# A change to a kernel

A Trainium2 kernel in Tile. Each change is traced through the code before it is run; then its result is given, and at the end why.

## The inputs

From the reference program:

~~~python
kernel_name = 'mk_cond_resid_d2_seqx_r2_6e4bb0'
_drawn_inputs = setup_inputs
def setup_inputs(seed: int=0):
    np.random.seed(seed)
    _w = jnp.asarray
    def _rec_inputs():
        import jax
        import jax.numpy as jnp
        _rk = jax.random.key(seed)
        x = -1.528e-05 + 0.9999 * jax.random.normal(jax.random.fold_in(_rk, 1), (128, 128, 512), jnp.float32)
        _lenS = 128 - jax.random.randint(jax.random.fold_in(_rk, 7), (128,), 0, max(1, 128 // 4) + 1, jnp.int32)
        _lenS2 = 128 - jax.random.randint(jax.random.fold_in(_rk, 8), (128,), 0, max(1, 128 // 4) + 1, jnp.int32)
        cond_1024 = -0.00608245 + 1.00131 * jax.random.normal(jax.random.fold_in(_rk, 11), (128, 512), jnp.float32)
        return (x, cond_1024)
    x, cond_1024 = _rec_inputs()
    def _L0_cond_setup():
        import jax, jax.numpy as jnp
        import numpy as np
        LATENT = 512
        key = jax.random.key(seed)
        k1, k2, k3, k4 = jax.random.split(key, 4)
        B, T, D = (64, 256, LATENT)
        h_t = jax.random.normal(k1, (B, D), dtype=jnp.float32)
        z = jax.random.normal(k2, (B, T, D), dtype=jnp.float32)
        bound = 1.0 / np.sqrt(2 * D)
        W = jax.random.uniform(k3, (D, 2 * D), minval=-bound, maxval=bound, dtype=jnp.float32)
        b = jax.random.uniform(k4, (D,), minval=-bound, maxval=bound, dtype=jnp.float32)
        alpha = jnp.full((D,), 0.1, dtype=jnp.float32)
        return {'h_t': h_t, 'z': z, 'W': W, 'b': b, 'alpha': alpha}
    _L0_cond_all = _L0_cond_setup()
    _L0_cond_in = {k: v for k, v in _L0_cond_all.items() if k in ('W', 'b', 'alpha')}
    del _L0_cond_all
    def _L1_cond_setup():
        import jax, jax.numpy as jnp
        import numpy as np
        N, T, D, H = (64, 256, 512, 512)
        key = jax.random.key(seed)
        k1, k2, k3, k4 = jax.random.split(key, 4)
        x = jax.random.normal(k1, (N, T, D), dtype=jnp.float32)
        h0 = jax.random.normal(k2, (N, H), dtype=jnp.float32)
        Wx = jax.random.normal(k3, (D, H), dtype=jnp.float32) / jnp.sqrt(jnp.float32(D))
        Wh = jax.random.normal(k4, (H, H), dtype=jnp.float32) / jnp.sqrt(jnp.float32(H))
        b = jnp.zeros((H,), dtype=jnp.float32)
        return {'x': x, 'h0': h0, 'Wx': Wx, 'Wh': Wh, 'b': b}
    _L1_cond_all = _L1_cond_setup()
    _L1_cond_in = {k: v for k, v in _L1_cond_all.items() if k in ('Wx', 'Wh', 'b')}
    del _L1_cond_all
    return {'x': x, 'cond_1024': cond_1024, 'L0_cond_W': _L0_cond_in['W'], 'L0_cond_b': _L0_cond_in['b'], 'L0_cond_alpha': _L0_cond_in['alpha'], 'L1_cond_Wx': _L1_cond_in['Wx'], 'L1_cond_Wh': _L1_cond_in['Wh'], 'L1_cond_b': _L1_cond_in['b']}
def setup_inputs(seed=0):
    import zlib
    import numpy as np
    out = dict(_drawn_inputs(seed))
    spreads = {'L0_cond_alpha': (0.10000000149011612, 0.6), 'L1_cond_b': (0.0, 0.1)}
    factors = {'L0_cond_b': 26.719}
    for name, (base, spread) in spreads.items():
        noise = np.random.default_rng([zlib.crc32(name.encode()), seed]).standard_normal(out[name].shape)
        drawn = base * np.exp(spread * noise) if base else spread * noise
        out[name] = jnp.asarray(drawn.astype(out[name].dtype))
    for name, factor in factors.items():
        out[name] = (out[name] * factor).astype(out[name].dtype)
    return out
~~~

## The kernel

This version passes the check below. Lines that stand in the diff are not repeated here, as marked.

~~~python
from contextlib import ExitStack
import concourse.bass as bass
import concourse.tile as tile
from concourse import mybir
from concourse._compat import with_exitstack
F32 = mybir.dt.float32
AF = mybir.ActivationFunctionType
ALU = mybir.AluOpType
@with_exitstack
def kernel_body(
    ctx: ExitStack,
    tc: tile.TileContext,
    x: bass.AP,
    cond: bass.AP,
    w0: bass.AP,
    b0: bass.AP,
    alpha: bass.AP,
    wx1: bass.AP,
    wh1: bass.AP,
    b1: bass.AP,
    out: bass.AP,
):
    nc = tc.nc
    N, T, D = x.shape
    P = 128
    C = D // P
    Q = 4
    S = 32
    G = 4
    H = G // 2
    NG = T // G
    AHEAD = 2 * G
    LAG = 2 * G + 1
    assert N == P and D == Q * C * S and T % G == 0
    const = ctx.enter_context(tc.tile_pool(name="const", bufs=1))
    xpool = ctx.enter_context(tc.tile_pool(name="xpool", bufs=5))
    opool = ctx.enter_context(tc.tile_pool(name="opool", bufs=3))
    tpool = ctx.enter_context(tc.tile_pool(name="tpool", bufs=5))
# ... lines 39 to 50 stand in the diff
        if t < 2 * G:
            return {
                2: [(0, 1, OUTER[6:])], 3: [(0, 2, OUTER[:2])], 4: [(0, 2, OUTER[2:4])],
                5: [(0, 2, OUTER[4:6])], 6: [(0, 2, OUTER[6:]), (1, 0, OUTER[:1])], 7: [(1, 0, OUTER[1:4])],
            }.get(t, [])
        if g == NG - 1:
            said = (
                [(1, g - 2, OUTER[4:])], [(1, g - 1, OUTER[:2])],
                [(1, g - 1, OUTER[2:4])], [(1, g - 1, OUTER[4:])],
            )[k]
        elif t >= T:
            said = [(1, NG - 1, (OUTER[0:1], OUTER[1:2], OUTER[2:3], OUTER[3:5], OUTER[5:])[t - T])] if t < T + 5 else []
        else:
            said = (
                [(1, g - 2, OUTER[4:])], [(0, g + 1, OUTER[:4])],
                [(0, g + 1, OUTER[4:])], [(1, g - 1, OUTER[:4])],
            )[k]
        return [x for x in said if 0 <= x[1] < NG]
    start, clock = [], 26.0
    for t in range(T + LAG + 4):
        start.append(clock)
# ... lines 72 to 78 stand in the diff
    o_view = out.rearrange("(a i) t (q r) -> t q i a r", i=S, q=Q)
    both = (nc.sync, nc.scalar)
    def load_x(t, engines=(nc.sync,)):
        x_in[t] = xpool.tile([P, C, P], F32, tag="x", name=f"x_{t}")
        for q in range(Q):
            engines[q % len(engines)].dma_start(out=x_in[t][q * S : (q + 1) * S], in_=x_view[t, q])
    def store(t, o):
        for q in range(Q):
            engine = both[q % 2] if t == T - 1 else nc.sync
            engine.dma_start(out=o_view[t, q], in_=o[q * S : (q + 1) * S])
    w_in = {}
    def load_w0(h, name):
        view = w0.rearrange("(a i) (h q r) -> h q i a r", i=S, h=2, q=Q)[h]
        tile_ = tpool.tile([P, C, G, P], F32, tag="T", name=f"{name}_in")
        w_in[name] = tile_.rearrange("p a m r -> p (a m) r")
        for q in range(Q):
            both[q % 2].dma_start(out=w_in[name][q * S : (q + 1) * S], in_=view[q])
    def load_w1(w, name):
        view = w.rearrange("(q c j) n -> q j c n", q=Q, c=C)
        tile_ = tpool.tile([P, C, G, P], F32, tag="T", name=f"{name}_in")
        w_in[name] = tile_.rearrange("p c m r -> p c (m r)")
        for q in range(Q):
            nc.sync.dma_start(out=w_in[name][q * S : (q + 1) * S], in_=view[q])
    rows = const.tile([S, 3, S], F32, tag="rows", name="rows")
# ... lines 103 to 109 stand in the diff
        for i, v in enumerate((b0, alpha, b1)):
            nc.gpsimd.dma_start(
                out=rows[: Q * C, i], in_=v.rearrange("(a j) -> a j", j=S)
            )
        cond_view = cond.rearrange("(a i) (q r) -> q i a r", i=S, q=Q)
        for q in range(Q):
            nc.gpsimd.dma_start(out=cond_in[q * S : (q + 1) * S], in_=cond_view[q])
    def small_vectors():
        nc.vector.transpose(turned, rows)
        for q in range(Q):
            nc.vector.tensor_copy(
                per_feature[q * S : (q + 1) * S], turned[:, :, q * C : (q + 1) * C]
            )
        nc.vector.tensor_scalar(leak, per_feature[:, 1], -1.0, 1.0, ALU.mult, ALU.add)
    def from_natural(dst, src):
        nc.vector.transpose(
            dst.rearrange("p c (a i) -> p c a i", i=S), src.rearrange("p a (c j) -> p c a j", j=S)
        )
    def to_natural(dst, src):
        nc.vector.transpose(
            dst.rearrange("p a (c j) -> p c a j", j=S), src.rearrange("p c (a i) -> p c a i", i=S)
        )
    def transpose_w0(w_T, name, kc):
        nc.vector.transpose(
            w_T[:, kc].rearrange("p m (q i) -> p m q i", i=S),
            w_in[name].rearrange("p (q m) (c j) -> p c m q j", q=Q, j=S)[:, kc],
        )
    def permute_w1(w_P, name, kc):
        nc.scalar.copy(
            w_P[:, kc].rearrange("p m (q j) -> p m q j", q=Q),
            w_in[name][:, kc].rearrange("p (q m j) -> p m q j", q=Q, m=C),
        )
    PAIRS = {
        "left": {1: (0, 0), 2: (0, 1), 4: (1, 1)}, "right": {1: (0, 0), 2: (1, 0), 3: (1, 1)},
# ... lines 144 to 157 stand in the diff
            6: (lambda: b(1, 1), lambda: out(0)),
            7: (lambda: b(1, 1), lambda: b(0, 1)),
# ... lines 160 to 250 stand in the diff
            for m in range(2):
                for c in range(C):
                    nc.tensor.matmul(
# ... lines 254 to 378 stand in the diff
            order = [(c, m) for c in range(C) for m in range(C)]
            if t > 0:
                order.sort(key=lambda p: (p[1] // 2, p[0], p[1]))
            for c, m in order:
                nc.tensor.matmul(
# ... lines 384 to 392 stand in the diff
        if k == 0:
            ring[g] = tpool.tile([P, C, G, P], F32, tag="T", name=f"T_{g}")
        from_natural(ring[g][:, :, k, :], x_in.pop(t))
    def at_of(t):
        g, k = divmod(t, G)
# ... lines 398 to 404 stand in the diff
            f = 2 * i + m
            nc.scalar.activation(
                gate[:, m], gate[:, m], AF.Sigmoid, bias=per_feature[:, 0, f : f + 1]
            )
    def mix0(t, i):
        gate = L0.state.pop((t, i))
        nc.vector.tensor_tensor(gate, gate, at_of(t)[:, two[i]], ALU.mult)
# ... lines 412 to 433 stand in the diff
        store(t, o)
    at(0.0, load_small)
    at(0.1, load_w0, 1, "wz")
    at(0.2, load_x, 0, both)
    for n, t in enumerate((4, 5, 6, 7)):
        at(0.3 + 0.01 * n, load_x, t, (both[t % 2],))
    at(0.4, load_w0, 0, "wh0")
    at(0.5, load_x, 1)
    at(12.5, small_vectors)
    at(9.5, prepare_x, 0)
    at(9.51, load_x, 2)
    for kc in range(C):
        at(10.0 + 0.6 * kc, transpose_w0, L0.w, "wz", kc)
    at(11.9, L0.input_product, 0)
    for t, time in ((4, 12.6), (5, 13.3), (6, 14.7), (7, 15.4)):
        at(time, prepare_x, t)
# ... lines 450 to 456 stand in the diff
    for kc in range(C):
        at(18.9 + 0.6 * kc, transpose_w0, L0.wh, "wh0", kc)
    at(start[0] + 1.0, prepare_x, 1)
    at(start[0] + 1.01, load_x, 3)
    at(start[0] + 1.02, load_w1, wx1, "wx")
    at(start[0] + 1.03, load_w1, wh1, "wh1")
    at(start[1] + 1.0, prepare_x, 2)
    at(start[2] + 1.0, prepare_x, 3)
    for kc in range(C):
# ... lines 466 to 474 stand in the diff
        if AHEAD <= t + AHEAD < T:
            at((now, start[0] + 2.0, start[0] + 3.0, start[1] + 3.0)[t] if t < G else now + 0.01, load_x, t + AHEAD)
        if t < T:
            for i in range(2):
                end = now + STATE * (1 + i) / 2
                at(now + STATE * i / 2, L0.state_product, t, i, h0)
# ... lines 481 to 489 stand in the diff
            now += STATE
        u = t - LAG
        if u >= 0:
            for i in range(2):
                end = now + STATE * (1 + i) / 2
# ... lines 495 to 538 stand in the diff
_INS = [
    "x", "cond_1024", "L0_cond_W", "L0_cond_b", "L0_cond_alpha",
    "L1_cond_Wx", "L1_cond_Wh", "L1_cond_b",
]
_OUTS = [((128, 128, 512), "float32")]
def kernel(**inputs):
    import numpy as _np
    import concourse.bacc as _bacc
    import concourse.tile as _tile
    from concourse import mybir as _mybir
    from concourse.bass_utils import run_bass_kernel_spmd as _run
    nc = _bacc.Bacc("TRN2", target_bir_lowering=False, num_devices=1)
    arrays, args = {}, []
    for name in _INS:
        a = _np.ascontiguousarray(inputs[name])
        arrays[f"in_{name}_dram"] = a
        args.append(nc.dram_tensor(f"in_{name}_dram", a.shape, _mybir.dt.from_np(a.dtype), kind="ExternalInput").ap())
    for i, (shape, dtype) in enumerate(_OUTS):
        dt = _mybir.dt.from_np(_np.dtype(dtype))
        args.append(nc.dram_tensor(f"out_{i}_dram", shape, dt, kind="ExternalOutput").ap())
    with _tile.TileContext(nc) as tc:
        kernel_body(tc, *args)
    r = _run(nc, [arrays], core_ids=[0])
    got = tuple(r.results[0][f"out_{i}_dram"] for i in range(len(_OUTS)))
    return got[0]
~~~

## The check

Each version is built for the chip and then run in the instruction-level simulator with its race detector on. The run must end, and the outputs must be finite and agree with the reference within bounds. A version can fail by a data race, a semaphore race, a deadlock, NaN or inf, wrong values, a read of memory that it has not written, or a refusal by the build. The simulator fills memory that was never written with NaN and refuses most reads of bytes that still belong to an earlier tile. Tile gives a tile its slot at its first write; tiles of one tag take their slots in the order in which the code first writes them, while other ready work may be reordered; a deadlock over slots is found when the kernel is built. The race detector takes semaphore waits and drains, with what follows from them, as order. Queue order serves between TensorE's matmuls and transposes, except in the row-tile case below; on another engine it does not order a compute instruction's write after an earlier compute instruction's read, whatever the distance. It also counts as data races, when nothing orders them, two engines on one PSUM bank and 32-partition quadrant, reads included; two matmuls from different row tiles of one tiling mode into one bank and quadrant; and two Pool instructions in which different Q7 cores both read or both write the same 16 partitions, the cores being counted from each operand's start partition. A wait on an engine's compute instruction covers its earlier compute instructions. Most reads of SBUF or PSUM bytes last written under another tensor's name are refused, padding included.

## Change 1, to the kernel above

~~~diff
--- before.py
+++ after.py
@@ -39,12 +39,13 @@
     spool = ctx.enter_context(tc.tile_pool(name="spool", bufs=1))
     cpool = ctx.enter_context(tc.tile_pool(name="cpool", bufs=1))
     hpool = ctx.enter_context(tc.tile_pool(name="hpool", bufs=2))
-    work = ctx.enter_context(tc.tile_pool(name="work", bufs=2))
     psum = ctx.enter_context(tc.tile_pool(name="psum", bufs=1, space=bass.MemoryType.PSUM))
     plan = []
     def at(time, fn, *args):
         plan.append((time, len(plan), fn, args))
     STATE, PRODUCT, DEEP = 3.57, 1.73, 1.56
+    def cost(layer, g):
+        return PRODUCT if (layer, g) == ("a", 1) else DEEP
     OUTER = 1, 2, 6, 5, 7, 3, 4
     def shares(t):
         g, k = divmod(t, G)
@@ -72,7 +73,7 @@
         layers = (t < T) + (t >= LAG)
         busy = STATE * layers + (STATE + 0.6 if t < G - 1 else 0.0)
         for layer, g, which in shares(t):
-            busy += (DEEP if layer == 0 and g > 1 else PRODUCT) * len(which)
+            busy += cost("ab"[layer], g) * len(which)
         clock += max(busy, STATE + (3.0 if t < T else 0.7))
     x_in = {}
     x_view = x.rearrange("(a i) t (q r) -> t q i a r", i=S, q=Q)
@@ -103,7 +104,7 @@
     turned = const.tile([S, 3, S], F32, tag="turned", name="turned")
     per_feature = const.tile([P, 3, C], F32, tag="per_feature", name="per_feature")
     leak = const.tile([P, C], F32, tag="leak", name="leak")
-    cond_in = work.tile([P, C, P], F32, tag="s", name="cond_in")
+    cond_in = opool.tile([P, C, P], F32, tag="o", name="cond_in")
     condT = const.tile([P, C, P], F32, tag="condT", name="condT")
     def load_small():
         nc.gpsimd.memset(rows, 0.0)
@@ -144,14 +145,15 @@
     }
     SUM = {5: 0, 6: 1, 7: 2, 3: 3}
     COMBINATION = {5: 0, 6: 1, 7: 2, 4: 3}
+    INNER = 1, 2, 6, 3, 7, 4, 5
     def sums(eng, out, a, which):
         one, two, op = {
             5: (lambda: a(1, 0), lambda: a(1, 1), ALU.add),
-            6: (lambda: out(0), lambda: a(0, 0), ALU.subtract),
+            6: (lambda: out(5), lambda: a(0, 0), ALU.subtract),
             7: (lambda: a(0, 0), lambda: a(1, 0), ALU.subtract),
-            3: (lambda: a(0, 1), lambda: out(1), ALU.subtract),
+            3: (lambda: a(0, 1), lambda: out(6), ALU.subtract),
         }[which]
-        eng.tensor_tensor(out(SUM[which]), one(), two(), op)
+        eng.tensor_tensor(out(which), one(), two(), op)
     def combinations(eng, out, b, which):
         one, two = {
             5: (lambda: b(0, 1), lambda: b(0, 0)),
@@ -160,91 +162,159 @@
             4: (lambda: b(1, 0), lambda: out(1)),
         }[which]
         eng.tensor_tensor(out(COMBINATION[which]), one(), two(), ALU.subtract)
-    banks = {}
-    def bank(tag, name):
-        banks[tag] = psum.tile([P, 4, P], F32, tag=tag, name=f"{tag}_{name}")
+    sets = {}
+    shared = {}
+    def pair_of(which):
+        return "56" if which in (5, 6) else "73"
+    def buffer(key, kind, shape):
+        if (key, kind) not in shared:
+            shared[key, kind] = spool.tile(shape, F32, tag=kind, name=f"{kind}_{key[0]}_{key[1]}")
+        return shared[key, kind]
     class Layer:
-        X, V, V2 = "B0", "B1", "A1"
-        def __init__(self, name):
-            self.name = name
-            self.S, self.kept, self.pre, self.state = {}, {}, {}, {}
+        def __init__(self, name, X, V):
+            self.name, self.X, self.V = name, X, V
+            self.kept, self.parts, self.state = {}, {}, {}
             self.w = const.tile([P, C, C, P], F32, tag=f"w{name}", name=f"w{name}")
             self.wh = const.tile([P, C, C, P], F32, tag=f"wh{name}", name=f"wh{name}")
             self.wc = const.tile([P, 4, 2, 2, P], F32, tag=f"wc{name}", name=f"wc{name}")
+            self.raw = const.tile([P, 3, 4, P], F32, tag=f"wr{name}", name=f"wr{name}")
+            self.nested = const.tile([P, 4, 4, P], F32, tag=f"wn{name}", name=f"wn{name}")
         def block(self, k, n):
             return self.w[:, 2 * k : 2 * k + 2, 2 * n : 2 * n + 2, :]
         def combine_weights(self, which, eng):
             combinations(eng, lambda j: self.wc[:, j], self.block, which)
+        def combine_raw(self, which, eng):
+            w = self.w.rearrange("p (k a) (n b) f -> p a b k n f", a=2, b=2)
+            combinations(eng, lambda j: self.raw[:, 0, j], lambda a, b: w[:, a, b, 0, 0], which)
+            combinations(eng, lambda j: self.raw[:, 1:3, j], lambda a, b: w[:, a, b, 1], which)
+        def combine_nested(self, which, eng):
+            combinations(eng, lambda j: self.nested[:, :, j], lambda a, b: self.wc[:, :, a, b], which)
         def act(self, g, i, k):
             return ring[g][:, 2 * k : 2 * k + 2, H * i : H * i + H, :]
-        def add_up(self, g, which):
-            if which == 5:
-                self.S[g] = spool.tile(
-                    [P, 4, 2, H, P], F32, tag=f"s{self.name}", name=f"s{self.name}_{g}"
+        def sum_of(self, g, which):
+            return buffer((self.name, g), "S" + pair_of(which), [P, 2, 2, H, P])[:, SUM[which] % 2]
+        def add_up(self, g, which, eng):
+            sums(eng, lambda j: self.sum_of(g, j), lambda i, k: self.act(g, i, k), which)
+        def add_up_raw(self, g, row, which, eng):
+            x = ring[g].rearrange("p (k a) (i b) n -> p b a i k n", a=2, b=2)
+            if row == 0:
+                out = buffer((self.name, g), "R12", [P, 2, 4, P])
+                sums(eng, lambda j: out[:, :, SUM[j]], lambda b, a: x[:, b, a, 0], which)
+            else:
+                out = buffer((self.name, g), "R4", [P, 4, P])
+                sums(eng, lambda j: out[:, SUM[j]], lambda b, a: x[:, b, a, 1, 1], which)
+        def add_up_nested(self, g, pair, which, eng):
+            S = shared[(self.name, g), "S" + pair]
+            out = buffer((self.name, g), "N" + pair, [P, 2, 4, P])
+            sums(eng, lambda j: out[:, :, SUM[j]], lambda b, a: S[:, :, a, b], which)
+        def left(self, g, outer, i=None):
+            if outer in SUM:
+                if i is None:
+                    return self.sum_of(g, outer)
+                if i in SUM:
+                    return shared[(self.name, g), "N" + pair_of(outer)][:, SUM[outer] % 2, SUM[i]]
+                b, a = PAIRS["left"][i]
+                return self.sum_of(g, outer)[:, a, b]
+            row, col = PAIRS["left"][outer]
+            if i is None:
+                return self.act(g, row, col)
+            if i in SUM:
+                r = shared[(self.name, g), "R12" if row == 0 else "R4"]
+                return r[:, col, SUM[i]] if row == 0 else r[:, SUM[i]]
+            b, a = PAIRS["left"][i]
+            return ring[g][:, 2 * col + a, 2 * row + b]
+        def right(self, outer, i=None):
+            if outer in COMBINATION:
+                o = COMBINATION[outer]
+                if i is None:
+                    return self.wc[:, o]
+                if i in COMBINATION:
+                    return self.nested[:, o, COMBINATION[i]]
+                return self.wc[(slice(None), o) + PAIRS["right"][i]]
+            k, n = PAIRS["right"][outer]
+            if i is None:
+                return self.block(k, n)
+            if i in COMBINATION:
+                return self.raw[:, k + n, COMBINATION[i]]
+            a, b = PAIRS["right"][i]
+            return self.w[:, 2 * k + a, 2 * n + b]
+        def multiply(self, g, outer, tag, first):
+            if first:
+                sets[tag] = psum.tile([P, 8, P], F32, tag=tag, name=f"{tag}_{self.name}_{g}_{outer}")
+            if (self.name, g) == ("a", 1):
+                ps = sets[tag][:, 0:4].rearrange("p (m h) b -> p m (h b)", m=2)
+                a, w = self.left(g, outer), self.right(outer)
+                for m in range(2):
+                    for c in range(2):
+                        nc.tensor.matmul(
+                            ps[:, m], w[:, c, m, :], a[:, c],
+                            start=first and m == 0 and c == 0, stop=c == 1, skip_group_check=True,
+                        )
+                return
+            for n, i in enumerate(INNER):
+                nc.tensor.matmul(
+                    sets[tag][:, n], self.right(outer, i), self.left(g, outer, i),
+                    start=first and n % 4 == 0, stop=True, skip_group_check=True,
                 )
-            sums(nc.gpsimd, lambda j: self.S[g][:, j], lambda i, k: self.act(g, i, k), which)
-        def left(self, g, i):
-            return self.S[g][:, SUM[i]] if i in SUM else self.act(g, *PAIRS["left"][i])
-        def right(self, i):
-            return self.wc[:, COMBINATION[i]] if i in COMBINATION else self.block(*PAIRS["right"][i])
-        def multiply(self, g, i, tag, first):
-            if first:
-                bank(tag, f"{self.name}_{g}_{i}")
-            ps = banks[tag].rearrange("p (m h) b -> p m (h b)", m=2)
-            a, w = self.left(g, i), self.right(i)
-            for m in range(2):
-                for c in range(2):
-                    nc.tensor.matmul(
-                        ps[:, m], w[:, c, m, :], a[:, c],
-                        start=first and m == 0 and c == 0, stop=c == 1, skip_group_check=True,
-                    )
-        def evacuate(self, dst, tag, half):
-            for m in range(2):
-                f = 2 * half + m
-                nc.scalar.activation(
-                    dst[:, 2 * m : 2 * m + 2], banks[tag][:, 2 * m : 2 * m + 2], AF.Identity,
-                    bias=per_feature[:, 2, f : f + 1],
+        def places(self, g):
+            return slice(0, 4 if (self.name, g) == ("a", 1) else 7)
+        def keep(self, g, i, tag):
+            self.kept[i] = spool.tile([P, 7, P], F32, tag=f"k_{i}", name=f"k{self.name}_{g}_{i}")
+            n = self.places(g)
+            nc.scalar.copy(self.kept[i][:, n], sets[tag][:, n])
+        def part(self, g, i, half):
+            if (g, i) not in self.parts:
+                name = "b" if g == 1 else self.name
+                self.parts[g, i] = cpool.tile(
+                    [P, 2, 7, P], F32, tag=f"c{name}_{i}", name=f"c{self.name}_{g}_{i}"
                 )
-        def keep(self, g, i, tag, half):
-            s = spool.tile([P, 4, P], F32, tag=f"k{self.name}_{i}", name=f"k{self.name}_{g}_{i}")
-            self.evacuate(s, tag, half)
-            self.kept[i] = s
-        def result(self, g, i, half):
-            self.pre[g, i, half] = cpool.tile(
-                [P, 4, P], F32, tag=f"c{self.name}_{i}{half}", name=f"c{self.name}_{g}_{i}{half}"
-            )
-            return self.pre[g, i, half]
+            return self.parts[g, i][:, half]
         def add(self, g, i, half, tag, kept):
-            nc.vector.tensor_tensor(self.result(g, i, half), banks[tag], self.kept[kept], ALU.add)
+            n = self.places(g)
+            nc.vector.tensor_tensor(self.part(g, i, half)[:, n], sets[tag][:, n], self.kept[kept][:, n], ALU.add)
         def last(self, g, tag):
-            self.evacuate(self.result(g, 1, 0), tag, 0)
+            n = self.places(g)
+            nc.scalar.copy(self.part(g, 1, 0)[:, n], sets[tag][:, n])
         def products(self, g, which, time):
-            X, V, V2 = self.X, self.V, self.V2
+            X, V = self.X, self.V
             plan_of = {
-                1: (X, True, self.keep, (g, "p1", X, 0)),
-                5: (V, True, self.keep, (g, "p5", V, 1)),
-                6: (X, False, self.keep, (g, "u2", X, 1)),
+                1: (X, True, self.keep, (g, "p1", X)),
+                5: (V, True, self.keep, (g, "p5", V)),
+                6: (X, False, self.keep, (g, "u2", X)),
                 3: (V, False, self.add, (g, 0, 1, V, "u2")),
                 7: (X, False, self.add, (g, 1, 1, X, "p5")),
-                2: (V2, True, self.add, (g, 0, 0, V2, "p1")),
+                2: (V, True, self.add, (g, 0, 0, V, "p1")),
                 4: (X, False, self.last, (g, X)),
             }
             for i in which:
                 tag, first, fn, args = plan_of[i]
                 at(time, self.multiply, g, i, tag, first)
-                time += PRODUCT
+                time += cost(self.name, g)
                 at(time + 0.05, fn, *args)
             return time
-        def from_inputs(self, t, half):
+        def gather(self, g, i, eng):
+            c = self.parts[g, i]
+            eng.tensor_tensor(c[:, :, 2:4], c[:, :, 2:4], c[:, :, 0:7:6], ALU.add)
+            eng.tensor_tensor(c[:, :, 4], c[:, :, 4], c[:, :, 2], ALU.add)
+        def terms(self, t, half):
             g, k = divmod(t, G)
-            return self.pre[g, k // H, half][:, k % H :: H]
+            c = self.part(g, k // H, half)
+            if (self.name, g) == ("a", 1):
+                return (c[:, k % H : 4 : H],)
+            if k % H == 0:
+                return c[:, 0:3:2], c[:, 1:4:2]
+            return c[:, 5:7], c[:, 4:5].broadcast_to([P, 2, P])
         def state_bank(self, t, half):
             self.state[t, half] = psum.tile(
                 [P, 2, P], F32, tag=f"r{half}{self.name}", name=f"r{half}{self.name}_{t}"
             )
             return self.state[t, half]
         def seed(self, t, half):
-            nc.scalar.copy(self.state_bank(t, half), self.from_inputs(t, half))
+            nc.scalar.copy(self.state_bank(t, half), self.terms(t, half)[0])
+        def seed_second(self, t, half):
+            for term in self.terms(t, half)[1:]:
+                ps = self.state[t, half]
+                nc.vector.tensor_tensor(ps, ps, term, ALU.add)
         def state_product(self, t, half, h):
             alone = (t, half) not in self.state
             ps = self.state_bank(t, half) if alone else self.state[t, half]
@@ -254,125 +324,6 @@
                         ps[:, m], self.wh[:, c, 2 * half + m, :], h[t - 1][:, c],
                         start=alone and m == 0 and c == 0, stop=c == C - 1, skip_group_check=True,
                     )
-    INNER = 1, 2, 6, 3, 7, 4, 5
-    class DeepLayer(Layer):
-        X, V, V2 = "A0", "B0", "B0"
-        def __init__(self, name):
-            super().__init__(name)
-            self.wi = const.tile([P, 2, 4, 4, P], F32, tag=f"wi{name}", name=f"wi{name}")
-            self.inner, self.parts = {}, {}
-        def combine_inner(self, kind, which, eng):
-            out = self.wi[:, kind]
-            if kind == 0:
-                w = self.w.rearrange("p (k a) (n b) f -> p a b k n f", a=2, b=2)
-                out = out.rearrange("p (k n) j f -> p j k n f", k=2)
-                combinations(eng, lambda j: out[:, j], lambda a, b: w[:, a, b], which)
-            else:
-                combinations(eng, lambda j: out[:, :, j], lambda a, b: self.wc[:, :, a, b], which)
-        def add_up_inner(self, g, kind, which, eng):
-            if kind == 0 and which == 5:
-                self.inner[g] = spool.tile([P, 2, 4, 4, P], F32, tag="inner", name=f"inner_{g}")
-            out = self.inner[g][:, kind]
-            if kind == 0:
-                x = ring[g].rearrange("p (k a) (i b) n -> p b a i k n", a=2, b=2)
-                out = out.rearrange("p (i k) j n -> p j i k n", i=2)
-                sums(eng, lambda j: out[:, j], lambda b, a: x[:, b, a], which)
-            else:
-                sums(eng, lambda j: out[:, :, j], lambda b, a: self.S[g][:, :, a, b], which)
-        def left_inner(self, g, outer, i):
-            if outer in SUM:
-                if i in SUM:
-                    return self.inner[g][:, 1, SUM[outer], SUM[i]]
-                b, a = PAIRS["left"][i]
-                return self.S[g][:, SUM[outer], a, b]
-            row, col = PAIRS["left"][outer]
-            if i in SUM:
-                return self.inner[g][:, 0, 2 * row + col, SUM[i]]
-            b, a = PAIRS["left"][i]
-            return ring[g][:, 2 * col + a, 2 * row + b]
-        def right_inner(self, outer, i):
-            if outer in COMBINATION:
-                o = COMBINATION[outer]
-                if i in COMBINATION:
-                    return self.wi[:, 1, o, COMBINATION[i]]
-                return self.wc[(slice(None), o) + PAIRS["right"][i]]
-            k, n = PAIRS["right"][outer]
-            if i in COMBINATION:
-                return self.wi[:, 0, 2 * k + n, COMBINATION[i]]
-            a, b = PAIRS["right"][i]
-            return self.w[:, 2 * k + a, 2 * n + b]
-        def multiply_deep(self, g, outer, tag, first):
-            for n, i in enumerate(INNER):
-                part, place = divmod(n, 4)
-                if first and place == 0:
-                    bank(f"{tag}{part}", f"{self.name}_{g}_{outer}")
-                nc.tensor.matmul(
-                    banks[f"{tag}{part}"][:, place], self.right_inner(outer, i),
-                    self.left_inner(g, outer, i),
-                    start=first and place == 0, stop=True, skip_group_check=True,
-                )
-        def halves(self, tag, other):
-            return ((banks[f"{tag}0"], other[:, 0:4]), (banks[f"{tag}1"][:, 0:3], other[:, 4:7]))
-        def keep_deep(self, g, i, tag):
-            self.kept[i] = spool.tile([P, 7, P], F32, tag=f"k{self.name}_{i}", name=f"k{self.name}_{g}_{i}")
-            for ps, s in self.halves(tag, self.kept[i]):
-                nc.scalar.copy(s, ps)
-        def part(self, g, i, half):
-            if (g, i) == (1, 1):
-                if (g, i, half) not in self.parts:
-                    self.parts[g, i, half] = opool.tile([P, C, P], F32, tag="o", name=f"c{self.name}_1{half}")
-                return self.parts[g, i, half]
-            if (g, i) == (1, 0) not in self.parts:
-                self.parts[1, 0] = spool.tile([P, 2, 4, H, P], F32, tag="sb", name=f"c{self.name}_10").rearrange(
-                    "p a b h n -> p a (b h) n"
-                )
-            if (g, i) not in self.parts:
-                self.parts[g, i] = cpool.tile(
-                    [P, 2, 7, P], F32, tag=f"c{self.name}_{i}", name=f"c{self.name}_{g}_{i}"
-                )
-            return self.parts[g, i][:, half]
-        def add_deep(self, g, i, half, tag, kept):
-            c = self.part(g, i, half)
-            k = self.kept[kept]
-            for (ps, out), (_, s) in zip(self.halves(tag, c), self.halves(tag, k)):
-                nc.vector.tensor_tensor(out, ps, s, ALU.add)
-        def last_deep(self, g, tag):
-            for ps, out in self.halves(tag, self.part(g, 1, 0)):
-                nc.scalar.copy(out, ps)
-        def products_deep(self, g, which, time):
-            plan_of = {
-                1: ("A", True, self.keep_deep, (g, "p1", "A")),
-                5: ("B", True, self.keep_deep, (g, "p5", "B")),
-                6: ("A", False, self.keep_deep, (g, "u2", "A")),
-                3: ("B", False, self.add_deep, (g, 0, 1, "B", "u2")),
-                7: ("A", False, self.add_deep, (g, 1, 1, "A", "p5")),
-                2: ("B", True, self.add_deep, (g, 0, 0, "B", "p1")),
-                4: ("A", False, self.last_deep, (g, "A")),
-            }
-            for i in which:
-                tag, first, fn, args = plan_of[i]
-                at(time, self.multiply_deep, g, i, tag, first)
-                time += DEEP
-                at(time + 0.05, fn, *args)
-            return time
-        def evacuate(self, dst, tag, half):
-            nc.scalar.copy(dst, banks[tag])
-        def result(self, g, i, half):
-            return self.part(g, i, half)[:, 0:4]
-        def gather(self, g, i, eng):
-            c = self.parts[g, i]
-            eng.tensor_tensor(c[:, :, 2:4], c[:, :, 2:4], c[:, :, 0:7:6], ALU.add)
-            eng.tensor_tensor(c[:, :, 4], c[:, :, 4], c[:, :, 2], ALU.add)
-        def seed_deep(self, t, half):
-            g, k = divmod(t, G)
-            c = self.part(g, k // H, half)
-            out = self.state_bank(t, half)
-            if g == 1:
-                nc.scalar.copy(out, c[:, k % H : 4 : H])
-            elif k % H == 0:
-                nc.vector.tensor_tensor(out, c[:, 0:3:2], c[:, 1:4:2], ALU.add)
-            else:
-                nc.vector.tensor_tensor(out, c[:, 5:7], c[:, 4:5].broadcast_to([P, 2, P]), ALU.add)
         def input_product(self, t):
             g, k = divmod(t, G)
             ps = [self.state_bank(t, half) for half in range(2)]
@@ -384,9 +335,9 @@
                     ps[m // 2][:, m % 2], self.w[:, c, m, :], ring[g][:, c, k],
                     start=c == 0 and m % 2 == 0, stop=False, skip_group_check=True,
                 )
-    L0, L1 = DeepLayer("a"), Layer("b")
+    L0, L1 = Layer("a", "A", "B"), Layer("b", "B", "A")
     ring = {}
-    h0, h1, s0 = {-1: condT}, {-1: condT}, {}
+    h0, h1 = {-1: condT}, {-1: condT}
     two = (slice(0, 2), slice(2, 4))
     def prepare_x(t):
         g, k = divmod(t, G)
@@ -398,7 +349,6 @@
         return ring[g][:, :, k]
     def gate0(t, i):
         if i == 0:
-            s0[t] = work.tile([P, C, P], F32, tag="s", name=f"s_{t}")
             h0[t] = hpool.tile([P, C, P], F32, tag="h0", name=f"h0_{t}")
         gate = L0.state[t, i]
         for m in range(2):
@@ -412,22 +362,22 @@
         for m in range(2):
             f = 2 * i + m
             nc.vector.scalar_tensor_tensor(
-                s0[t][:, f], h0[t - 1][:, f], leak[:, f : f + 1], gate[:, m], ALU.mult, ALU.add
+                h0[t][:, f], h0[t - 1][:, f], leak[:, f : f + 1], gate[:, m], ALU.mult, ALU.add
             )
     def tanh0(t, i):
-        nc.scalar.activation(h0[t][:, two[i]], s0[t][:, two[i]], AF.Tanh)
-    def residual(t, i, h):
-        r = at_of(t)[:, two[i]]
-        nc.gpsimd.tensor_tensor(r, r, h[t][:, two[i]], ALU.add)
+        nc.scalar.activation(h0[t][:, two[i]], h0[t][:, two[i]], AF.Tanh)
+    def residual(t, h):
+        nc.gpsimd.tensor_tensor(at_of(t), at_of(t), h[t], ALU.add)
     def tanh1(t, i):
         if i == 0:
             h1[t] = hpool.tile([P, C, P], F32, tag="h1", name=f"h1_{t}")
         ps = L1.state.pop((t, i))
         if t == 0:
-            first = work.tile([P, 2, P], F32, tag="first", name=f"first_{i}")
-            nc.vector.tensor_tensor(first, ps, L1.from_inputs(t, i), ALU.add)
-            ps = first
-        nc.scalar.activation(h1[t][:, two[i]], ps, AF.Tanh)
+            for term in L1.terms(t, i):
+                nc.vector.tensor_tensor(ps, ps, term, ALU.add)
+        for m in range(2):
+            f = 2 * i + m
+            nc.scalar.activation(h1[t][:, f], ps[:, m], AF.Tanh, bias=per_feature[:, 2, f : f + 1])
     def finish(t):
         o = opool.tile([P, C, P], F32, tag="o", name=f"o_{t}")
         to_natural(o, at_of(t))
@@ -450,7 +400,7 @@
     for i, time in ((5, 14.0), (6, 16.1), (7, 16.8), (4, 17.5)):
         at(time, L0.combine_weights, i, nc.vector)
     for i, time in ((5, 16.2), (6, 17.4), (3, 18.7), (7, 20.0)):
-        at(time, L0.add_up, 1, i)
+        at(time, L0.add_up, 1, i, nc.gpsimd)
     L0.products(1, OUTER[:1], 14.4)
     L0.products(1, OUTER[1:6], 17.4)
     at(18.2, from_natural, condT, cond_in)
@@ -466,9 +416,29 @@
         at(start[3] + 0.1 + 0.4 * kc, permute_w1, L1.w, "wx", kc)
         at(start[5] + 0.1 + 0.4 * kc, permute_w1, L1.wh, "wh1", kc)
     for n, i in enumerate((5, 6, 7, 4)):
-        at(start[1] + 1.3 * n, L0.combine_inner, 0, i, nc.gpsimd)
-        at(start[2] + 1.3 * n, L0.combine_inner, 1, i, nc.gpsimd)
-        at(start[5] + 1.0 + 1.3 * n, L1.combine_weights, i, nc.gpsimd)
+        at(start[1] + 1.3 * n, L0.combine_raw, i, nc.gpsimd)
+        at(start[2] + 1.3 * n, L0.combine_nested, i, nc.gpsimd)
+        at(start[4] + 1.3 * n, L1.combine_weights, i, nc.gpsimd)
+        at(start[5] + 3.0 + n, L1.combine_raw, i, nc.vector)
+        at(start[5] + 1.3 * n, L1.combine_nested, i, nc.gpsimd)
+    for n, i in enumerate((5, 6, 3, 7)):
+        at(start[3] + 0.5 * n, L0.add_up, 2, i, nc.gpsimd)
+        for row in range(2):
+            at(start[2] + 5.6 + 0.1 * n, L0.add_up_raw, 2, row, i, nc.vector)
+        for pair in ("56", "73"):
+            at(start[3] + 4.4 + 0.1 * n, L0.add_up_nested, 2, pair, i, nc.vector)
+        at(start[6] + 1.0 + n, L1.add_up, 0, i, nc.gpsimd)
+        at(start[5] + 4.0 + 0.1 * n, L1.add_up_raw, 0, 0, i, nc.vector)
+        at(start[7] + 1.0 + 0.1 * n, L1.add_up_raw, 0, 1, i, nc.vector)
+        at(start[7] + 0.9 + 0.1 * n, L1.add_up_nested, 0, "56", i, nc.vector)
+        at(start[7] + 5.0 + 0.1 * n, L1.add_up_nested, 0, "73", i, nc.vector)
+    def sum_up(layer, g, outer, b, c):
+        for n, i in enumerate((5, 6, 3, 7)):
+            at(outer[n // 2] + 0.1 * n, layer.add_up, g, i, nc.gpsimd)
+            at(b + 0.1 + 0.01 * n, layer.add_up_raw, g, 0, i, nc.vector)
+            at(b + (3.3, 3.31, 5.1, 5.11)[n], layer.add_up_nested, g, "56", i, nc.vector)
+            at(c + 0.1 + 0.01 * n, layer.add_up_nested, g, "73", i, nc.vector)
+            at(c + (3.3, 3.31, 5.1, 5.11)[n], layer.add_up_raw, g, 1, i, nc.vector)
     for t in range(T + LAG):
         g, k = divmod(t, G)
         now = start[t]
@@ -481,9 +451,10 @@
                 at(end + 0.05, gate0, t, i)
                 at(end + 0.5, mix0, t, i)
                 at(end + 1.75, tanh0, t, i)
-                at(end + 2.3, residual, t, i, h0)
                 if G <= t + 1 < T:
-                    at(end + (1.85 if g == 1 or t + 1 == G else 1.66), L0.seed_deep, t + 1, i)
+                    at(end + 1.85, L0.seed, t + 1, i)
+                    at(now + 6.5, L0.seed_second, t + 1, i)
+            at(end + 1.8, residual, t, h0)
             now += STATE
         if t < G - 1:
             at(now + 0.6, L0.input_product, t + 1)
@@ -495,44 +466,33 @@
                 at(now + STATE * i / 2, L1.state_product, u, i, h1)
                 at(end + 0.05, tanh1, u, i)
                 if u + 1 < T:
-                    due = min(now + STATE + 2 * PRODUCT + 0.1, start[t + 1] - 0.05)
-                    at(end + 0.5 if (u + 1) % G else due, L1.seed, u + 1, i)
-                at(end + 0.6, residual, u, i, h1)
-            at(start[t + 1] + 0.6 if u + 1 < T else end + 1.4, finish, u)
+                    if (u + 1) % G:
+                        copy, add = end + 0.6, end + 1.05
+                    else:
+                        copy, add = (start[t + 1] + x if t + 1 < T else start[t + 1] - 0.02 for x in (0.05, 1.4))
+                    at(copy, L1.seed, u + 1, i)
+                    at(add, L1.seed_second, u + 1, i)
+            at(end + 0.7, residual, u, h1)
+            at(start[t + 1] + 6.35 if t + 1 < T else end + 1.4, finish, u)
             now += STATE
         for layer, group, which in shares(t):
-            if layer == 1:
-                now = L1.products(group, which, now)
-            elif group == 1:
-                now = L0.products(group, which, now)
-            else:
-                now = L0.products_deep(group, which, now)
+            now = (L0, L1)[layer].products(group, which, now)
         if t < G:
             at((start[1] + 5.5, start[1] + 6.3, start[2] + 1.1, start[2] + 5.5)[t], prepare_x, t + AHEAD)
         elif t + AHEAD < T:
-            at(start[t + 1] + 0.7, prepare_x, t + AHEAD)
+            at(start[t + 1] + 6.4, prepare_x, t + AHEAD)
         if k == G - 1 and 2 <= g + 1 < NG:
-            for i in range(2):
-                at(start[t] + 0.3 + 5.9 * i, L0.gather, g + 1, i, nc.vector)
-        if k == 0 and t > 0:
-            a, b = start[t], start[t + 1]
-            if g + 1 < NG:
-                for i, pool, raw, nested in (
-                    (5, a + 1.5, a + 1.45, b + 1.45), (6, a + 7.0, a + 5.8, b + 5.8),
-                    (3, a + 9.0, a + 6.5, b + 6.5), (7, a + 10.0, a + 7.2, b + 7.2),
-                ):
-                    n = (5, 6, 3, 7).index(i)
-                    if t == G:
-                        pool, raw, nested = start[3] + 0.5 * n, start[2] + 5.6 + 0.1 * n, start[3] + 4.4 + 0.1 * n
-                    elif t == 2 * G:
-                        pool, nested = a + (1.5, 3.0, 4.3, 6.0)[n], b + (0.2, 0.9, 7.3, 7.4)[n]
-                    at(pool, L0.add_up, g + 1, i)
-                    at(raw, L0.add_up_inner, g + 1, 0, i, nc.vector)
-                    at(nested, L0.add_up_inner, g + 1, 1, i, nc.vector)
-            if 0 <= g - 1 < NG:
-                for n, i in enumerate((5, 6, 3, 7)):
-                    one, after = start[t + 1 + n // 2], start[t + 2 + n // 2]
-                    at(one + (0.04, 0.55)[n % 2] * (after - one), L1.add_up, g - 1, i)
+            at(start[t] - 0.9, L0.gather, g + 1, 0, nc.vector)
+            at(start[t + 1] - 0.9, L0.gather, g + 1, 1, nc.vector)
+        if k == 1 and 0 <= g - 2 < NG:
+            at(start[t] - (0.9 if t < T else 0.03), L1.gather, g - 2, 0, nc.vector)
+            at(start[t] + 1.0 if t >= T else start[t + 1] - 0.9, L1.gather, g - 2, 1, nc.vector)
+        if k == 0 and 3 <= g + 1 < NG:
+            sum_up(L0, g + 1, (start[t] + 9.0, start[t + 1] + 9.0), start[t + 1], start[t + 2])
+        if k == 2 and 1 <= g - 1 < NG - 2:
+            sum_up(L1, g - 1, (start[t] + 9.0, start[t + 1] + 9.0), start[t + 1], start[t + 2])
+        if t in (T - G, T):
+            sum_up(L1, g - 1, (start[t] + 0.01, start[t + 1] - 0.9), start[t], start[t + 1])
     with tc.manual_schedule():
         for _, _, fn, args in sorted(plan, key=lambda p: p[:2]):
             fn(*args)
~~~

### Trace

1. The diff, hunk by hunk.
- Pools: `work` goes; `cost` is added.
- Clock: `busy` uses `cost`.
- `cond_in` moves to opool tag "o".
- `sums` calls `out(which)`; `INNER` moves up.
- `Layer` absorbs `DeepLayer`: PSUM sets "A" and "B" [P,8,P]; `raw` and `nested` weights; shared spool tags S56, S73, R12, R4, N56, N73; `k_*` shared; cpool tags `ca_*`, `cb_*`; `seed` plus `seed_second`.
- Cell: the update and tanh run in place in `h0`; the L1 bias moves into `tanh1`; `residual` covers both halves.
- Schedule: new times for sums, gathers, seeds, finish and `prepare_x`.

2. PSUM. "A" and "B" are 8*128*4 = 4096 B each, so 2+2 banks. `r0a`, `r1a`, `r0b`, `r1b` take 4 padded banks. Total 8 of 8, which fits.

3. SBUF bytes per partition. const: w and wh 32768, wc 16384, raw 12288, nested 16384, condT 2048, rows and turned 768, per_feature and leak about 96: 80736. xpool 10240, opool 6144, tpool 40960. spool: 4096*5+2048 = 22528, plus kept 3*3584 = 10752. cpool 4*7168 = 28672. hpool 8192. Sum 208224. The Trainium skill's SBUF page gives about 208 KiB usable; about 4,600 B remain.

4. Accumulation bits. Are the bits cleared in both banks of a set? `start=first and n % 4 == 0` fires at n=0 (first bank) and n=4 (second). Places 1–3 and 5–6 find clear bits and overwrite, as the skill's PSUM page states for a matmul without first_mm. Group ("a",1) uses only places 0:4, and `places` returns 0:4 for its copies. Place 7 is never read.

5. Can the other layer's products break an open chain in X? L0 has X=A, V=B; L1 the reverse. In the steady state L0 group g+1 runs at k=1 and 2, L1 group g-1 at k=3 and its remainder at the next k=0. At t=6, `(0, 2, OUTER[6:])` ends L0's chain before `(1, 0, OUTER[:1])` opens. The tail has only L1. No chains interleave, so the shared `kept` tags are safe too.

6. Indices. SUM%2 maps 5,6 to 0,1 of S56 and 7,3 to 0,1 of S73. `out(6)` for sum 3 reads S56 of the same group. `x[:, b, a, 0]` is [P,k,n], matching `out[:, :, SUM[j]]` of R12; row 1 needs only column 1, since PAIRS left has (1,1) alone there. `raw[:, k + n]` gives 0,1,2 for (0,0),(1,0),(1,1), matching the two `combine_raw` writes. Shapes agree.

7. Shared sum slots, middle trip. Does a new tile's first write precede in code the last read of the old one? Both-layer steps last 11.82 (three products) or 13.38 (four). L0's S56 is written at start[4g]+9, while the previous L1 readers ran at step 4g-1. L0's S73 is written at start[4g+1]+9.2; L1's outers 7 and 3 ran at start[4g]+7.14 and +8.70. L1's S56 comes at start[4g+2]+9, L0's outers 6 and 5 at step 4g+1. L1's S73 comes at start[4g+3]+9.2, L0's 7 and 3 at step 4g+2. R12 changes hands at start[4g+1]+0.1 and start[4g+3]+0.1; R4 at start[4g+2]+3.3 and start[4g+4]+3.3, after outer 4 at steps 4g and 4g+2. N tags follow the same spacing. Each read is earlier.

8. First trips. L0 group 2: raw at start[2]+5.6, after `prepare_x(11)` at start[2]+5.5; S at start[3]; nested at start[3]+4.4; outer 6 at start[4]+3.57. L1 group 0: S56 at start[6]+1, N56 at start[7]+0.9, outer 6 at start[7]+5.13; R4 at start[7]+1, after L0's outer 4 at step 6. Step 8 lasts 8.25, so `start[t] + 9.0` lands at start[9]+0.75, still before N56 at start[9]+3.3. L1's weights: wc ends at start[4]+3.9, nested at start[5]+3.9, raw at start[5]+6; first use is start[6]+3.57.

9. Last trips. At t=124, group 30's S73 is written at start[125]-0.7, which is 11.12; group 29's outer 3 is at 8.70. Its R12 and S56 follow step 123. At t=128 group 31's R12 is at +0.1, product 1 at +3.57. L0's residual for t=127 is at start[127]+5.37, before these sums.

10. Does L1's residual alter ring data that L1 products still need? Group g' ends its products by step 4g'+8; residual(4g') is at step 4g'+9. For 31: products at 132, residual at 133.

11. cpool. L0 group 1 uses `cb_*`; its seeds for t=4,5 finish by step 4, and L1's first `cb_0` write is at step 7. Its `cb_1` ends with the seed of t=7 at step 6, L1's first write at step 8. L0's `ca_1`: seed_second at +6.5, product 7's add at +8.75. L1 at t=127: seed_second(119) at 8.19 precedes the add at 8.75. At t=129 the add of product 2 is at 5.18, seed_second(121) at 4.62.

12. Gathers. Step 10: product 3's add is at 10.31, `gather(3,0)` at 10.92. Step 132: the add is at 5.18, gather at start[133]-0.03 = 6.66, then seed and seed_second at -0.02 in plan order. `gather(31,1)` at start[133]+1 follows `last` at +0.05.

13. `seed_second` before `state_product`? In L0 +6.5 is below the shortest step, 6.69. In L1 after t=133 steps last 4.27, and half 1's add is at 4.62, past the next start. Does the matmul beat it? `now + STATE * i / 2` puts half 1's product at start+1.785, the add at start+0.35. It holds. The ACT and DVE writes leave the bits alone, and earlier matmuls in each `r` bank set them, so products add onto the seed.

14. Operand rules. `tensor_tensor(ps, ps, term)` has one PSUM input and writes fp32, which the PSUM page permits. No GpSimd instruction in the diff touches PSUM: its operands are ring, h, spool and const tiles.

15. Ring slots. ring[5] is first written by `prepare_x(20)` at start[13]+6.4; ring[0]'s last reader, `finish(3)`, is at start[13]+6.35. The general trip has the same 0.05 gap. The later `prepare_x` still precedes the sums: x 4g+7 at start[4g]+6.4, sums from start[4g]+9.

16. Cell. `h0[t]` is written by the update per f, turned in place by tanh, and read by residual at end+1.8, after tanh0 at end+1.75. The bias enters L1 once, as `bias=per_feature[:, 2, f : f + 1]`; the evacuations no longer add it. `cond_in` is [P,C,P], equal to tag "o", and is read at 18.2, long before the first `finish`.

17. Weighing. No slot cycle, stale read or doubled term was found. The riskiest new access is the first write of S73/R4 tiles shared between layers, closed by `outer[n // 2]` and the `c` offset in `sum_up`. Residual risks are the unseen small tiles against about 4,600 B and two-level rounding in L1. The forecast is a pass.

Verdict before the run: it passes the check (chance of passing: 88 in 100).

### Result

The version passed the check.

## Why change 1 passed

A near version deadlocked:

~~~text
DeadlockException: Deadlock detected!
Tile T_5_1339 (needed by I-1340, InstStreamTranspose from kernel.py::126) is waiting for a slot of tag 'T' of pool 'tpool' (bufs=5); all of that tag's slots are held by T_0_145, T_1_180, T_2_379, T_3_586, T_4_877.
If the tiles on a line above must be live at the same time, raise bufs= for their tag or give some of them another tag.
  line 519, in kernel: with _tile.TileContext(nc) as tc:
~~~

From that version to this one:

~~~diff
--- before.py
+++ after.py
@@ -433,7 +433,7 @@
         at(start[7] + 0.9 + 0.1 * n, L1.add_up_nested, 0, "56", i, nc.vector)
         at(start[7] + 5.0 + 0.1 * n, L1.add_up_nested, 0, "73", i, nc.vector)
-    def sum_up(layer, g, a, b, c, late=9.0):
+    def sum_up(layer, g, outer, b, c):
         for n, i in enumerate((5, 6, 3, 7)):
-            at((a, a, b, b)[n] + late + 0.1 * n, layer.add_up, g, i, nc.gpsimd)
+            at(outer[n // 2] + 0.1 * n, layer.add_up, g, i, nc.gpsimd)
             at(b + 0.1 + 0.01 * n, layer.add_up_raw, g, 0, i, nc.vector)
             at(b + (3.3, 3.31, 5.1, 5.11)[n], layer.add_up_nested, g, "56", i, nc.vector)
@@ -481,5 +481,5 @@
             at((start[1] + 5.5, start[1] + 6.3, start[2] + 1.1, start[2] + 5.5)[t], prepare_x, t + AHEAD)
         elif t + AHEAD < T:
-            at(start[t] + 6.3, prepare_x, t + AHEAD)
+            at(start[t + 1] + 6.4, prepare_x, t + AHEAD)
         if k == G - 1 and 2 <= g + 1 < NG:
             at(start[t] - 0.9, L0.gather, g + 1, 0, nc.vector)
@@ -489,9 +489,9 @@
             at(start[t] + 1.0 if t >= T else start[t + 1] - 0.9, L1.gather, g - 2, 1, nc.vector)
         if k == 0 and 3 <= g + 1 < NG:
-            sum_up(L0, g + 1, start[t], start[t + 1], start[t + 2])
+            sum_up(L0, g + 1, (start[t] + 9.0, start[t + 1] + 9.0), start[t + 1], start[t + 2])
         if k == 2 and 1 <= g - 1 < NG - 2:
-            sum_up(L1, g - 1, start[t], start[t + 1], start[t + 2])
+            sum_up(L1, g - 1, (start[t] + 9.0, start[t + 1] + 9.0), start[t + 1], start[t + 2])
         if t in (T - G, T):
-            sum_up(L1, g - 1, start[t], start[t], start[t + 1], 0.01)
+            sum_up(L1, g - 1, (start[t] + 0.01, start[t + 1] - 0.9), start[t], start[t + 1])
     with tc.manual_schedule():
         for _, _, fn, args in sorted(plan, key=lambda p: p[:2]):
~~~

The place that decides is the ring tag "T" with bufs=5. `prepare_x(20)` opens ring[5], so it needs the slot of ring[0], whose last reader in code order is `finish(3)`. That call is traced at u=3, t=12, from `start[t + 1] + 6.35`, which is start[13]+6.35. The passing version traces `prepare_x(20)` from `at(start[t + 1] + 6.4, prepare_x, t + AHEAD)`, which is start[13]+6.4, so all uses of T_0 come first and the slot can be released.

The near version had `start[t] + 6.3`, hence start[12]+6.3. Step 12 lasts 11.82, so the write of T_5 came well before `finish(3)`. The schedule is manual, so that order stands. The message agrees: T_5 waits for a slot of tag "T", and T_0 to T_4 hold all five. T_0 could be freed only after later instructions: L1's residual for t=3 and the calls `finish(2)` and `finish(3)`. The deciding rule is the slot rule given with the check, which the message shows at work.

Before change 1 the pair stood at `start[t + 1] + 0.6` and `start[t + 1] + 0.7`. The change moved `finish` to 6.35 and `prepare_x` to 6.4, keeping the order. The `sum_up` edits do not touch this pair.

The trace in hindsight. The forecast was right. Step 15 decided it: it sets `prepare_x(20)` at start[13]+6.4 against `finish(3)` at start[13]+6.35, the pair that the near version reversed. Step 17 named the shared S73/R4 tiles as riskiest; the near run broke at the ring instead. One number is false. Step 8 says of L1's combined weights "first use is start[6]+3.57". `shares(6)` puts L0's outer 4 there, and L1's outer 1 follows one DEEP later, at start[6]+5.13. The weights are ready in either case. The pass settles step 17's doubts about space against about 4,600 B and about rounding in L1, for the simulator and its bounds; a chip was not run.

To carry over. When a change shifts both the last read of a pooled ring tile and the first write that reuses its slot under a manual schedule, compute both trace times for one concrete reuse and confirm that the read comes first.
